# A change to a kernel

A Trainium2 kernel in raw Bass. Each change is traced through the code before it is run; then its result is given, and at the end why.

## The inputs

From the reference program:

~~~python
kernel_name = 'mk_sandwich_d2_jaxref_r8_217b43'
~~~

The reference program's inputs, by name, type and shape:

~~~text
L0_attn_hidden_states: float32 [2, 1024, 256]
L0_attn_Wq: float32 [2048, 256]
L0_attn_bq: float32 [2048]
L0_attn_Wk: float32 [2048, 256]
L0_attn_bk: float32 [2048]
L0_attn_Wv: float32 [2048, 256]
L0_attn_bv: float32 [2048]
L0_attn_Wo: float32 [256, 2048]
L0_attn_bo: float32 [256]
L0_ffn_w1: float32 [704, 256]
L0_ffn_w2: float32 [704, 256]
L0_ffn_w3: float32 [256, 704]
L1_attn_wq: float32 [256, 256]
L1_attn_wk: float32 [256, 64]
L1_attn_wv: float32 [256, 64]
L1_attn_wo: float32 [256, 256]
L1_ffn_w_gate: float32 [1024, 256]
L1_ffn_w_up: float32 [1024, 256]
L1_ffn_w_down: float32 [256, 1024]
~~~

## The kernel

This version passes the check below. Parts that the changes do not touch are left out, as marked.

~~~python
from contextlib import ExitStack
import concourse.bass as bass
from concourse import mybir
F32 = mybir.dt.float32
F16 = mybir.dt.float16
BF16 = mybir.dt.bfloat16
ALU = mybir.AluOpType
ACT = mybir.ActivationFunctionType
AX = mybir.AxisListType
P = 128
B, S, D = 2, 1024, 256
NT = B * S // P
TB = S // P
KT = D // P
BANK = 512
EPS = 1e-5
WSCALE = 64.0
# ... lines 18 to 22 left out
class Core:
    def __init__(self, nc, ctx):
        self.nc = nc
        self.ctx = ctx
        self.x = self.sb("x", [P, NT, D], F32)
        self.y = self.sb("y", [P, NT, D], F32)
        self.xT_hi = self.sb("xT_hi", [P, KT, B * S], F16)
        self.xT_lo = self.sb("xT_lo", [P, KT, B * S], F16)
        self.ident = self.sb("ident", [P, P], F32)
        self.ident_b = self.sb("ident_b", [P, P], BF16)
        self.ones_b = self.sb("ones_b", [P, P], BF16)
        self.ones = self.sb("ones", [P, P], F32)
        self.scale_b = self.sb("scale_b", [P, 1], BF16)
        self.mask_kq = self.sb("mask_kq", [P, P], BF16)
        self.mask_qk = self.sb("mask_qk", [P, P], BF16)
        self.sems = []
        self.passed = nc.alloc_semaphore(name="passed")
        self.psum = ctx.enter_context(nc.psum_tensor("psum", [P, 8, BANK], F32))
    def sb(self, name, shape, dt, ctx=None):
        return (ctx or self.ctx).enter_context(self.nc.sbuf_tensor(name, shape, dt))
    def sem(self, name):
        self.sems.append(self.nc.alloc_semaphore(name=name))
        return self.sems[-1]
# ... lines 46 to 52 left out
def constants(c, x_in):
    nc = c.nc
    x_loaded, filled, selected = c.sem("x_loaded"), c.sem("filled"), c.sem("selected")
    with nc.Block() as block:
# ... lines 57 to 63 left out
        def _(pool):
            for buf, value in ((c.ident, 0.0), (c.ident_b, 0.0), (c.mask_kq, 0.0), (c.mask_qk, 0.0),
                               (c.ones_b, 1.0), (c.ones, 1.0), (c.scale_b, WSCALE)):
                pool.memset(buf[:, :], value).then_inc(filled, 1)
# ... lines 68 to 76 left out
TPC = BANK // P
CHUNKS = NT // TPC
def wait(eng, sem, value):
    if not (isinstance(value, int) and value <= 0):
        eng.wait_ge(sem, value)
class Moments:
    STEPS = 9
    def __init__(self, c, name, groups, ctx, unit=1.0):
        self.c, self.groups, self.eps = c, groups, EPS * unit * unit
        sb = lambda n, *shape: c.sb(f"{name}_{n}", [P, NT, *shape], F32, ctx)
        self.stats = sb("stats", 6)
        (self.msum, self.mdif, self.sq, self.m2, self.var, self.sd, self.inv, self.quo, self.avg, self.half,
         self.rstd, self.shift) = (sb(n) for n in ("msum", "mdif", "sq", "m2", "var", "sd", "inv", "quo", "avg",
                                                   "half", "rstd", "shift"))
        self.stats_ready, self.step, self.var_ready, self.sd_ready, self.norm_ready = (
            c.sem(f"{name}_{n}") for n in ("stats_ready", "step", "var_ready", "sd_ready", "norm_ready"))
    def statistics(self, dve, src, t0, t1):
        for t in range(t0, t1):
            dve.bn_stats(self.stats[:, t, :], src[:, t:t + 1, :]).then_inc(self.stats_ready, 1)
    def then_wait(self, dve, g, k, ins):
        ins.then_inc(self.step, 1)
# ... lines 98 to 104 stand in the diff
        self.then_wait(dve, g, 3, dve.tensor_tensor(self.mdif[:, t0:t1], mean(0), mean(1), ALU.subtract))
        dve.tensor_scalar(self.m2[:, t0:t1], self.m2[:, t0:t1], 1.0 / D, self.eps, ALU.mult, ALU.add).then_inc(self.step, 1)
        self.then_wait(dve, g, 5, dve.tensor_tensor(self.sq[:, t0:t1], self.mdif[:, t0:t1], self.mdif[:, t0:t1], ALU.mult))
        dve.scalar_tensor_tensor(out=self.var[:, t0:t1], in0=self.sq[:, t0:t1], scalar=0.25, in1=self.m2[:, t0:t1],
                                 op0=ALU.mult, op1=ALU.add).then_inc(self.var_ready, 1)
    def root(self, act, g):
        t0, t1 = self.groups[g]
        act.wait_ge(self.var_ready, g + 1)
        act.activation(self.sd[:, t0:t1], self.var[:, t0:t1], ACT.Sqrt).then_inc(self.sd_ready, 1)
    def normaliser(self, dve, g):
        t0, t1 = self.groups[g]
        dve.wait_ge(self.var_ready, g + 1)
        dve.wait_ge(self.sd_ready, g + 1)
        self.then_wait(dve, g, 6, dve.reciprocal(self.inv[:, t0:t1], self.sd[:, t0:t1]))
        self.then_wait(dve, g, 7, dve.tensor_tensor(self.quo[:, t0:t1], self.var[:, t0:t1], self.inv[:, t0:t1], ALU.mult))
        self.then_wait(dve, g, 8, dve.tensor_tensor(self.avg[:, t0:t1], self.quo[:, t0:t1], self.sd[:, t0:t1], ALU.add))
        self.then_wait(dve, g, 9, dve.reciprocal(self.half[:, t0:t1], self.avg[:, t0:t1]))
        dve.scalar_tensor_tensor(out=self.shift[:, t0:t1], in0=self.msum[:, t0:t1], scalar=-1.0, in1=self.half[:, t0:t1],
                                 op0=ALU.mult, op1=ALU.mult).then_inc(self.norm_ready, 1)
        dve.tensor_scalar(self.rstd[:, t0:t1], self.half[:, t0:t1], 2.0, None, ALU.mult).then_inc(self.norm_ready, 1)
class Extra:
    sync = gpsimd_first = lambda self, eng: None
class Loads(Extra):
    def __init__(self, loads):
        self.sync = loads
def norm_and_turn(c, name, extra):
    FIRST = TPC
    NP = NT // 2
    with ExitStack() as ctx:
        xn = c.sb(f"{name}_xn", [P, 4, 2, D], F32, ctx)
        norm = Moments(c, name, [(0, FIRST), (FIRST, NT)], ctx)
        xn_ready, turned, hi_ready, lo_ready = (
            c.sem(f"{name}_{n}") for n in ("xn_ready", "turned", "hi_ready", "lo_ready"))
# ... lines 138 to 141 left out
        with c.nc.Block() as block:
# ... lines 143 to 149 left out
            def _(dve):
                def low(m):
                    dve.wait_ge(hi_ready, m + 1)
                    dve.tensor_tensor(c.xT_lo[:, :, pair(m)], bank(m), c.xT_hi[:, :, pair(m)], ALU.subtract).then_inc(lo_ready, 1)
# ... lines 154 to 164 left out
            def _(act):
                def scale(m):
                    act.wait_ge(norm.norm_ready, 2 if 2 * m < FIRST else 4)
                    wait(act, turned, m - 3)
                    for t in (2 * m, 2 * m + 1):
                        act.activation(xn[:, m % 4, t % 2:t % 2 + 1, :], c.x[:, t:t + 1, :], ACT.Identity,
                                       bias=norm.shift[:, t:t + 1], scale=norm.rstd[:, t:t + 1]).then_inc(xn_ready, 1)
# ... lines 172 to 179 left out
                norm.root(act, 1)
                for m in range(2, NP + 1):
                    if m < NP:
                        scale(m)
# ... lines 184 to 186 left out
            def _(pe):
                for m in range(NP):
                    pe.wait_ge(xn_ready, 2 * m + 2)
# ... lines 190 to 192 left out
                                                xn[:, m % 4, j, k * P:(k + 1) * P], c.ident[:, :])
                    last.then_inc(turned, 1)
def program(nc, ins, out):
    with ExitStack() as ctx:
        c = Core(nc, ctx)
# ... lines 198 to 206 stand in the diff
            def with_weights(loads):
                norm_and_turn(c, "mid2", Loads(lambda sp: (loads(sp), raw.load(sp))))
            attention_1(c, ins, with_weights)
            c.end_phase()
            normed_ffn(c, "f1", HighLow(c, raw, wctx), 1.0, 1.0 / WSCALE, False, out)
def spans(lo, hi):
    while lo < hi:
# ... lines 214 to 220 stand in the diff
    BLOCKS = [t + 1 for t in ORDER]
    CHUNKS_AT = [0, 2, 3, 5, 6, 8, 9, 11]
    NC = 12
    SPLIT_AT = {1: 1, 0: 2, 2: 3}
    W_SCALE = (WSCALE * 16 * float(HD0) ** -0.5, WSCALE, WSCALE)
    w_in = [ins[f"L0_attn_W{n}"].rearrange("(k p) o -> p k o", p=P) for n in "qkv"]
# ... lines 227 to 230 left out
    with ExitStack() as ctx:
        sb = lambda n, shape, dt=F32: c.sb(f"a0_{n}", shape, dt, ctx)
        sem = lambda n: c.sem(f"a0_{n}")
# ... lines 234 to 236 left out
        wo_raw = sb("wo_raw", [P, H0, D])
        wo_hi, wo_lo = sb("wo_hi", [P, H0, D], F16), sb("wo_lo", [P, H0, D], F16)
        bias, head_bias = sb("bias", [P, 2, H0]), sb("head_bias", [P, 2])
# ... lines 240 to 249 left out
        scaled = sem("scaled")
        tables, w_loaded, wo_loaded, bias_loaded = sem("tables"), sem("w_loaded"), sem("wo_loaded"), sem("bias_loaded")
        whi_ready, wlo_ready, bias_ready = sem("whi_ready"), sem("wlo_ready"), sem("bias_ready")
        wohi_ready, wo_ready = sem("wohi_ready"), sem("wo_ready")
        row_made, row_ready, const_made, const_ready = (sem(n) for n in ("row_made", "row_ready", "const_made", "const_ready"))
        proj_made, lin_ready, cos_ready = sem("proj_made"), sem("lin_ready"), sem("cos_ready")
        swapped = [sem(f"swapped{i}") for i in range(2)]
        sin_done, rope_ready, rhi_ready, qk_ready = sem("sin_done"), sem("rope_ready"), sem("rhi_ready"), sem("qk_ready")
        vals_made, vhi_ready, v_ready = sem("vals_made"), sem("vhi_ready"), sem("v_ready")
# ... lines 259 to 261 left out
        rsum_ready, out_made, y_done = sem("rsum_ready"), sem("out_made"), sem("y_done")
# ... lines 263 to 277 left out
        def exists(u):
            return not isinstance(u, int) or 0 <= u < NU
# ... lines 280 to 304 left out
        with nc.Block() as block:
# ... lines 306 to 329 left out
            def _(pool):
                pool.wait_ge(scaled, 2)
                def turn(v, i):
                    n, ch = 4 * v + i, i % 2
                    pool.wait_ge(swapped[ch], 32 * (2 * v + i // 2) + 32)
                    pool.tensor_tensor(swp[:, ch, :], swp[:, ch, :], sin[:, (i % 2) * BANK:(i % 2 + 1) * BANK], ALU.mult).then_inc(sin_done, 1)
                    pool.wait_ge(sin_done, n + 1)
                    pool.wait_ge(cos_ready, n + 1)
                    wait(pool, qk_ready, n - 1)
                    pool.tensor_tensor(rope[:, ch, :], swp[:, ch, :], cosd[:, ch, :], ALU.add).then_inc(rope_ready, 1)
                def low(v, b, i):
                    n, (j, ch) = 4 * v + i, PROJ[i]
                    tok = slice(ch * BANK, (ch + 1) * BANK)
                    pool.wait_ge(rhi_ready, n + 1)
                    pool.tensor_tensor(lo[j][:, b, tok], rope[:, ch, :], hi[j][:, b, tok], ALU.subtract).then_inc(qk_ready, 1)
                def target(v, b):
                    turn(v, 0)
                    turn(v, 1)
                    low(v, b, 0)
                    turn(v, 2)
                    low(v, b, 1)
                    turn(v, 3)
                    low(v, b, 2)
                    low(v, b, 3)
                target(0, 0)
                target(1, 1)
# ... lines 356 to 361 stand in the diff
                    j, ch = PROJ[i]
                    pe.wait_ge(wlo_ready, 3 * h + SPLIT_AT[j])
                    tok = slice(b * S + ch * BANK, b * S + (ch + 1) * BANK)
                    terms = [(w_hi, c.xT_hi), (w_hi, c.xT_lo), (w_lo, c.xT_hi)]
                    for n, (a, m, k) in enumerate([(a, m, k) for k in range(KT) for a, m in terms]):
# ... lines 367 to 407 left out
                def context(u, b, p):
# ... lines 409 to 413 left out
                    for at, j0, j1 in chunks(p):
                        pe.wait_ge(pt_lo_done, NC * u + at + 1)
                        for j in range(j0, j1):
                            cols = slice(j * P, (j + 1) * P)
# ... lines 418 to 511 left out
            def _(act):
# ... lines 513 to 540 left out
                def exponent(u, b, p):
                    act.wait_ge(max_done, 8 * u + p + 1)
                    act.activation(prob[p % 2][:, (p // 2) % 2, 0:BLOCKS[p] * P], scores_row(p), ACT.Exp,
                                   bias=nmax[:, b, p:p + 1], accum_out=rowsum[:, b, p:p + 1]).then_inc(exp_done, 1)
                def context_hi(u, b, g):
                    act.wait_ge(ctx_made, 8 * u + 4 * g + 4)
                    wait(act, out_made, 4 * (u - 1) + 2 * g + 2)
                    act.activation(ctx_hi[:, g, :], c.psum[:, 5, :], ACT.Copy).then_inc(ctx_hi_done, 1)
                def unit(h, b):
                    u = 2 * h + b
                    for p in range(TB):
# ... lines 552 to 578 left out
                            vals_hi(u + 1, 1 - b, 0)
                        if p == 3 and exists(u + 1):
                            vals_hi(u + 1, 1 - b, 1)
                            rope_hi(u + 1, 1 - b, 3)
                        if p == 6 and exists(u + 2):
# ... lines 584 to 589 stand in the diff
                for table in (cos, sin):
                    act.activation(table[:, :], table[:, :], ACT.Copy, scale=1.0 / (4 * WSCALE)).then_inc(scaled, 1)
                linear(0, 0, 0)
                linear(0, 0, 1)
                linear(0, 0, 2)
# ... lines 595 to 601 left out
                act.activation(wo_hi[:, :, :], wo_raw[:, :, :], ACT.Copy, scale=WSCALE).then_inc(wohi_ready, 1)
# ... lines 603 to 608 left out
                rope_hi(1, 1, 0)
                act.wait_ge(const_made, 1)
                act.activation(const_y[:, :], c.psum[:, 4, 0:D], ACT.Copy, scale=WSCALE).then_inc(const_ready, 1)
                act.activation(c.y[:, TB + 2:TB + 6, :], c.psum[:, 4, 0:D].unsqueeze(1).broadcast_to([P, 4, D]),
                               ACT.Copy, scale=WSCALE).then_inc(const_ready, 1)
# ... lines 614 to 619 stand in the diff
                dve.wait_ge(bias_loaded, 32)
                def weight_lo(h, j):
                    dve.wait_ge(whi_ready, 3 * h + SPLIT_AT[j])
                    dve.scalar_tensor_tensor(out=w_lo[:, j, :, :], in0=w_raw[:, j, :, :], scalar=W_SCALE[j], in1=w_hi[:, j, :, :],
                                             op0=ALU.mult, op1=ALU.subtract).then_inc(wlo_ready, 1)
                def bias_of(h):
                    at = slice(h, h + 1) if isinstance(h, int) else bass.ds(h, 1)
                    dve.tensor_scalar(head_bias[:, 0:1], bias[:, 0, at], W_SCALE[0], None, ALU.mult)
                    dve.tensor_scalar(head_bias[:, 1:2], bias[:, 1, at], W_SCALE[1], None, ALU.mult).then_inc(bias_ready, 1)
                def cosine(v, h, i):
# ... lines 630 to 632 left out
                    wait(dve, rope_ready, n - 1)
                    dve.scalar_tensor_tensor(out=cosd[:, ch, :], in0=work(PROJ_SLOT[i], 0, BANK), scalar=head_bias[:, j:j + 1],
                                             in1=cos[:, ch * BANK:(ch + 1) * BANK], op0=ALU.add, op1=ALU.mult).then_inc(cos_ready, 1)
                def vals_lo(v, b, i):
                    dve.wait_ge(vhi_ready, 2 * v + i + 1)
                    dve.scalar_tensor_tensor(out=v_lo[:, b, 4 * i:4 * i + 4, :],
                                             in0=work(VALS_SLOT[i], 0, BANK).rearrange("p (t n) -> p t n", t=4), scalar=1.0 / WSCALE,
                                             in1=v_hi[:, b, 4 * i:4 * i + 4, :], op0=ALU.mult, op1=ALU.subtract).then_inc(v_ready, 1)
                def add_out(u, h, b, i):
# ... lines 642 to 650 left out
                    last.then_inc(y_done, 1)
                def turned_lo(u, b, p):
                    for at, j0, j1 in chunks(p):
                        dve.wait_ge(pt_hi_done, NC * u + at + 1)
                        cols = slice(j0 * P, j1 * P)
# ... lines 656 to 665 left out
                def unit(h, b):
                    u = 2 * h + b
                    for p in range(TB):
# ... lines 669 to 697 left out
                        if p == 5 and exists(u + 2):
                            cosine(u + 2, h + 1, 1)
                        if p == 6:
                            add_out(u, h, b, 0)
                            if exists(u + 2):
# ... lines 703 to 708 stand in the diff
                for i in range(4):
                    cosine(0, 0, i)
                vals_lo(0, 0, 0)
                vals_lo(0, 0, 1)
                dve.wait_ge(wohi_ready, 1)
                dve.scalar_tensor_tensor(out=wo_lo[:, :, :], in0=wo_raw[:, :, :], scalar=WSCALE, in1=wo_hi[:, :, :],
                                         op0=ALU.mult, op1=ALU.subtract).then_inc(wo_ready, 1)
                dve.wait_ge(row_made, 1)
                dve.tensor_tensor(const_row[:, :], c.psum[0:1, 5, 0:D], bias_o[:, :], ALU.add).then_inc(row_ready, 1)
# ... lines 718 to 720 left out
                maximum(0, 0, 1)
                cosine(1, 0, 2)
                turned_lo(0, 0, 0)
                maximum(0, 0, 2)
                dve.wait_ge(const_ready, 2)
# ... lines 726 to 731 stand in the diff
        self.tiles = -(-width // P)
        self.cols = self.tiles * D
        self.buf = c.sb(f"{name}_raw", [P, 3, self.cols], F32, ctx)
        self.loaded = c.nc.alloc_semaphore(name=f"{name}_loaded")
        self.landed = 64 if width % P else 48
    def pieces(self, piece):
        half = self.tiles // 2 * P
        return [[(0, slice(0, half)), (1, slice(0, half))], [(0, slice(half, self.tiles * P)), (1, slice(half, self.tiles * P))],
                [(2, slice(0, D))]][piece]
    def view(self, buf, j):
        return buf[:, j, :].rearrange("p (k n) -> p k n", k=KT if j < 2 else self.tiles)
    def load(self, sp):
        full, rest = self.width // P, self.width % P
        for j in range(3):
            dst, src = self.view(self.buf, j), self.ins_w[j]
# ... lines 747 to 752 left out
            for to, data in pieces:
                sp.dma_start(to, data).then_inc(self.loaded, 16)
class LoadPadded(Extra):
    def __init__(self, c, raw, loads):
        self.c, self.raw, self.loads = c, raw, loads
        self.padded = c.sem(f"{raw.name}_padded")
    def sync(self, sp):
        self.loads(sp)
        sp.wait_ge(self.padded, 3)
    def gpsimd_first(self, pool):
        raw = self.raw
# ... lines 764 to 789 stand in the diff
            dve.wait_ge(self.total_ready, 1)
            dve.tensor_scalar(self.gam[:, :], self.total, 1.0 / (self.raw.width * D), self.W_EPS, ALU.mult, ALU.add).then_inc(self.thr, 1)
            dve.wait_ge(self.thr, 1)
            dve.tensor_scalar(self.pos[:, :], self.gam[:, :], 0.5, None, ALU.mult).then_inc(self.thr, 1)
            dve.tensor_scalar(self.neg[:, :], self.gam[:, :], -0.5, None, ALU.mult).then_inc(self.thr, 1)
            dve.wait_ge(self.thr, 3)
        for n, (j, cols) in enumerate(self.raw.pieces(piece)):
            dve.tensor_scalar(self.raw.view(self.below, j)[:, :, cols], self.raw.view(self.raw.buf, j)[:, :, cols],
                              self.neg[:, j:j + 1], None, ALU.is_lt).then_inc(self.below_ready, 1)
            dve.wait_ge(self.below_ready, 2 * piece + n + 1)
            dve.scalar_tensor_tensor(out=self.raw.view(self.ternary, j)[:, :, cols], in0=self.raw.view(self.raw.buf, j)[:, :, cols],
                                     scalar=self.pos[:, j:j + 1], in1=self.raw.view(self.below, j)[:, :, cols],
                                     op0=ALU.is_gt, op1=ALU.subtract).then_inc(self.ready, 1)
class HighLow:
    def __init__(self, c, raw, ctx):
        self.c, self.raw = c, raw
        self.part = [c.sb(f"w_{n}", [P, 3, raw.cols], F16, ctx) for n in ("hi", "lo")]
        self.parts = [[raw.view(part, j) for part in self.part] for j in range(3)]
        self.hi_made, self.ready = (c.sem(n) for n in ("w_hi_made", "w_lo_made"))
    def scalar(self, act, piece):
        if piece == 0:
            act.wait_ge(self.raw.loaded, self.raw.landed)
        for j, cols in self.raw.pieces(piece):
            act.activation(self.parts[j][0][:, :, cols], self.raw.view(self.raw.buf, j)[:, :, cols], ACT.Copy,
                           scale=WSCALE).then_inc(self.hi_made, 1)
    def tensor(self, pe):
        pass
    def vector(self, dve, piece):
        for n, (j, cols) in enumerate(self.raw.pieces(piece)):
# ... lines 819 to 831 stand in the diff
        sig, gate = sb("sig", [P, 2, BANK]), sb("gate", [P, 2, BANK])
# ... lines 833 to 840 stand in the diff
        gate_made, up_made, sig_ready, gate_ready, hid_ready, hid_hi, hid_lo = (
            sem(n) for n in ("gate_made", "up_made", "sig_ready", "gate_ready", "hid_ready", "hid_hi", "hid_lo"))
        down_made, y_ready, e_normed, e_scaled, e_added, stored = (
            sem(n) for n in ("down_made", "y_ready", "e_normed", "e_scaled", "e_added", "stored"))
        def hidden(j, s):
            return c.psum[:, 2 * j + s % 2, :]
        with c.nc.Block() as block:
            @block.tensor
            def _(pe):
                def turn(ch):
                    for g in range(2):
                        pe.wait_ge(xn_ready, TPC * ch + 2 * g + 2)
                        wait(pe, lo_ready, 2 * (ch - 1) + g + 1)
# ... lines 854 to 858 left out
                def gate_up(ch, ht):
# ... lines 860 to 862 left out
                    if ch == 0 and ht in (0, HT // 2):
                        pe.wait_ge(weights.ready, 2 if ht == 0 else 4)
                    wait(pe, hid_ready, s - 1)
# ... lines 866 to 871 left out
                def down(ch):
                    if ch == 0:
                        pe.wait_ge(weights.ready, 5)
                    for t in range(TPC):
                        if t % 2 == 0:
                            wait(pe, y_ready, 2 * (ch - 1) + t // 2 + 1)
                        for ht in range(HT):
                            if t == 0:
                                pe.wait_ge(hid_lo, ch * HT + ht + 1)
                            for n, (wi, xi) in enumerate(TERMS):
                                last = pe.matmul(c.psum[:, 4 + t // 2, t % 2 * D:t % 2 * D + D],
                                                 hidT[xi][:, ch % 2, ht, t * P:(t + 1) * P], w_parts[2][wi][:, ht, :],
                                                 start=(ht == 0 and n == 0), stop=(ht == HT - 1 and n == len(TERMS) - 1))
                        if t % 2 == 1:
                            last.then_inc(down_made, 1)
                weights.tensor(pe)
                turn(0)
                for ch in range(CHUNKS):
                    for ht in range(HT):
                        gate_up(ch, ht)
                        if ht == 1 and ch >= 1:
                            down(ch - 1)
                        if ht == TURN_AT[ch] and ch + 1 < CHUNKS:
# ... lines 895 to 897 left out
            def _(act):
                def scale_y():
                    act.wait_ge(y_norm.norm_ready, 2)
                    for t in range(TPC):
# ... lines 902 to 912 stand in the diff
                        act.wait_ge(turned, m + 1)
                        act.activation(c.xT_hi[:, :, m * 2 * P:(m + 1) * 2 * P],
                                       c.psum[:, 6 + g, :].rearrange("p (k n) -> p k n", k=KT), ACT.Copy).then_inc(hi_ready, 1)
                def sigmoid(s):
                    act.wait_ge(gate_made, s + 1)
                    wait(act, hid_ready, s - 1)
                    act.activation(sig[:, s % 2, :], hidden(0, s), ACT.Sigmoid, scale=unscale).then_inc(sig_ready, 1)
                def hidden_high(s):
                    ch, ht = s // HT, s % HT
                    act.wait_ge(hid_ready, s + 1)
                    if ht == 0:
# ... lines 924 to 943 stand in the diff
                        s = ch * HT + ht
# ... lines 945 to 952 stand in the diff
                            scale_x(ch + 1)
                        if ht == 1 and ch >= 1:
                            result(ch - 1)
                        if ht == TURN_AT[ch] and ch + 1 < CHUNKS:
                            high(ch + 1)
                hidden_high(NS - 1)
                e_norm.root(act, CHUNKS - 2)
                result(CHUNKS - 1)
                e_norm.root(act, CHUNKS - 1)
                act.wait_ge(e_norm.norm_ready, 2 * CHUNKS)
                for t in range(NT - TPC, NT):
                    act.activation(c.y[:, t:t + 1, :], c.y[:, t:t + 1, :], ACT.Identity, bias=e_norm.shift[:, t:t + 1],
                                   scale=e_norm.rstd[:, t:t + 1]).then_inc(e_normed, 1)
# ... lines 966 to 974 stand in the diff
                    e_norm.variance(dve, ch)
                def low(ch):
                    for g in range(2):
                        m = 2 * ch + g
                        dve.wait_ge(hi_ready, m + 1)
                        dve.tensor_tensor(c.xT_lo[:, :, m * 2 * P:(m + 1) * 2 * P],
                                          c.psum[:, 6 + g, :].rearrange("p (k n) -> p k n", k=KT),
                                          c.xT_hi[:, :, m * 2 * P:(m + 1) * 2 * P], ALU.subtract).then_inc(lo_ready, 1)
                def product(s):
                    dve.wait_ge(sig_ready, s + 1)
                    g = sig[:, s % 2, :]
                    if not sigmoid_only:
                        dve.scalar_tensor_tensor(out=gate[:, s % 2, :], in0=hidden(0, s), scalar=unscale * unscale,
                                                 in1=g, op0=ALU.mult, op1=ALU.mult).then_inc(gate_ready, 1)
# ... lines 989 to 991 left out
                    wait(dve, hid_lo, s - 1)
                    dve.tensor_tensor(hid[:, s % 2, :], hidden(1, s), g, ALU.mult).then_inc(hid_ready, 1)
                def hidden_low(s):
                    ch, ht = s // HT, s % HT
# ... lines 996 to 1011 stand in the diff
                        s = ch * HT + ht
# ... lines 1013 to 1022 stand in the diff
                            low(ch + 1)
                        if ht == 3 and ch == 0:
                            weights.vector(dve, 2)
                        if ht == 3 and ch >= 1:
                            e_variance(ch - 1)
                hidden_low(NS - 1)
                e_norm.normaliser(dve, CHUNKS - 2)
                e_variance(CHUNKS - 1)
                e_norm.normaliser(dve, CHUNKS - 1)
            @block.gpsimd
            def _(pool):
                def add_y(t):
# ... lines 1035 to 1049 stand in the diff
                        pool.wait_ge(e_norm.norm_ready, 2 * (t // TPC) + 2)
                        pool.wait_ge(xn_ready, t + TPC)
                    pool.tensor_scalar(c.y[:, t:t + 1, :], c.y[:, t:t + 1, :], e_norm.rstd[:, t:t + 1], e_norm.shift[:, t:t + 1],
                                       ALU.mult, ALU.add).then_inc(e_scaled, 1)
                    pool.wait_ge(e_scaled, t + 1)
                    add_end(t)
                for t in range(TPC):
                    pool.wait_ge(e_normed, t + 1)
                    add_end(NT - TPC + t)
                pool.wait_ge(e_added, NT)
            if out is not None:
                @block.sync
                def _(sp):
                    ov = out.rearrange("b (t p) d -> p (b t) d", p=P)
                    for ch in range(CHUNKS):
                        sp.wait_ge(e_added, TPC * (ch + 1))
                        tiles = slice(TPC * ch, TPC * (ch + 1))
                        sp.dma_start(ov[:, tiles, :], c.x[:, tiles, :]).then_inc(stored, 16)
                    sp.wait_ge(stored, 16 * CHUNKS)
def attention_1(c, ins, before):
# ... lines 1070 to 1076 left out
    with ExitStack() as ctx:
        sb = lambda n, shape, dt=F32: c.sb(f"a1_{n}", shape, dt, ctx)
        sem = lambda n: c.sem(f"a1_{n}")
# ... lines 1080 to 1100 left out
        with ExitStack() as pctx:
# ... lines 1102 to 1109 left out
            loaded, consts, zeroed, lined = sem("loaded"), sem("consts"), sem("zeroed"), sem("lined")
# ... lines 1111 to 1122 left out
            with nc.Block() as block:
# ... lines 1124 to 1146 left out
                def _(act):
# ... lines 1148 to 1158 left out
                    for half in range(2):
                        act.wait_ge(v_made, half + 1)
                        act.activation(v_all[:, half * 8:half * 8 + 8, :],
                                       c.psum[:, 6 + half, :].rearrange("p (t o) -> p t o", t=8), ACT.Copy,
                                       scale=1.0 / WSCALE).then_inc(v_done, 1)
# ... lines 1164 to 1202 left out
                def _(dve):
# ... lines 1204 to 1214 left out
                    def turn_job(ch, cb, m):
                        rows, pos = 64 if jobs[m][0] == "k" else P, slice(cb * BANK, (cb + 1) * BANK)
# ... lines 1217 to 1275 left out
        WORK = [job for job in JOBS if job[0] not in "XC"]
# ... lines 1277 to 1281 left out
        with ExitStack() as actx:
# ... lines 1283 to 1298 left out
            with nc.Block() as block:
# ... lines 1300 to 1307 left out
                def _(pe):
                    def work_free(job):
                        n = WORK.index(job)
                        if n >= 3:
                            before = WORK[n - 3]
# ... lines 1313 to 1401 left out
                def _(dve):
# ... lines 1403 to 1416 left out
                    def maxima(w, half):
                        cols = slice(half * BANK, (half + 1) * BANK)
# ... lines 1419 to 1492 left out
        return np.arange(S, dtype=np.float32)[:, None] * inv_freq[None, :]
# ... lines 1494 to 1539 left out
~~~

## The check

Each version is built for the chip and then run in the instruction-level simulator with its race detector on. The run must end, and the outputs must be finite and agree with the reference within bounds. A version can fail by a data race, a semaphore race, a deadlock, NaN or inf, wrong values, a read of memory that it has not written, or a refusal by the build. The simulator fills memory that was never written with NaN and refuses most reads of bytes that still belong to an earlier tile. The race detector takes semaphore waits and drains, with what follows from them, as order. Queue order serves between TensorE's matmuls and transposes, except in the row-tile case below; on another engine it does not order a compute instruction's write after an earlier compute instruction's read, whatever the distance. It also counts as data races, when nothing orders them, two engines on one PSUM bank and 32-partition quadrant, reads included; two matmuls from different row tiles of one tiling mode into one bank and quadrant; and two Pool instructions in which different Q7 cores both read or both write the same 16 partitions, the cores being counted from each operand's start partition. A wait on an engine's compute instruction covers its earlier compute instructions. Most reads of SBUF or PSUM bytes last written under another tensor's name are refused, padding included.

## Change 1, to the kernel above

~~~diff
--- before.py
+++ after.py
@@ -98,7 +98,7 @@
         dve.wait_ge(self.step, g * self.STEPS + k)
     def variance(self, dve, g):
         t0, t1 = self.groups[g]
-        dve.wait_ge(self.stats_ready, t1)
+        dve.wait_ge(self.stats_ready, t1 - self.groups[0][0])
         mean, square = (lambda h: self.stats[:, t0:t1, 1 + 3 * h]), (lambda h: self.stats[:, t0:t1, 2 + 3 * h])
         dve.tensor_tensor(self.msum[:, t0:t1], mean(0), mean(1), ALU.add).then_inc(self.step, 1)
         dve.tensor_tensor(self.m2[:, t0:t1], square(0), square(1), ALU.add).then_inc(self.step, 1)
@@ -198,9 +198,10 @@
         constants(c, ins["L0_attn_hidden_states"])
         with ExitStack() as wctx:
             raw = RawWeights(c, "f0", F0, [ins[f"L0_ffn_w{j}"] for j in (1, 2, 3)], wctx)
-            attention_0(c, ins, lambda loads: norm_and_turn(c, "in", LoadPadded(c, raw, loads)), raw)
+            lead = FirstBatch(c, raw, wctx)
+            attention_0(c, ins, lambda loads: norm_and_turn(c, "in", LoadPadded(c, raw, loads)), raw, lead)
             c.end_phase()
-            normed_ffn(c, "f0", Ternary(c, raw, wctx), WSCALE, 1.0, True)
+            normed_ffn(c, "f0", Ternary(c, raw, lead.mag, wctx), WSCALE, 1.0, True, lead=lead)
         c.end_phase()
         with ExitStack() as wctx:
             raw = RawWeights(c, "f1", F1, [ins[f"L1_ffn_w_{n}"] for n in ("gate", "up", "down")], wctx)
@@ -214,7 +215,7 @@
         end = min(hi, (lo // BANK + 1) * BANK)
         yield lo, end
         lo = end
-def attention_0(c, ins, before, raw):
+def attention_0(c, ins, before, raw, lead):
     nc = c.nc
     NU = 2 * H0
     ORDER = [7, 0, 6, 1, 5, 2, 4, 3]
@@ -356,6 +357,7 @@
                 with pool.Fori(1, H0) as h:
                     target(2 * h, 0)
                     target(2 * h + 1, 1)
+                lead.gpsimd(pool)
             @block.tensor
             def _(pe):
                 def proj(v, h, b, i):
@@ -584,6 +586,8 @@
                             linear(u + 2, h + 1, 2)
                         if p == 7 and exists(u + 2):
                             rope_hi(u + 2, b, 0)
+                        if not exists(u + 1):
+                            lead.scalar(act, p, wo_raw[:, 0:raw.cols // D, :].rearrange("p h d -> p (h d)"))
                 for j in (1, 0, 2):
                     weight_hi(0, j)
                 act.wait_ge(tables, 48)
@@ -614,6 +618,7 @@
                 turned_hi(0, 0, 0)
                 exponent(0, 0, 2)
                 units(act, unit)
+                lead.scalar_last(act)
             @block.vector
             def _(dve):
                 dve.wait_ge(scaled, 2)
@@ -703,6 +708,10 @@
                                 cosine(u + 2, h + 1, 2)
                         if p == 7:
                             add_out(u, h, b, 1)
+                        if not exists(u + 1):
+                            if p == 1:
+                                dve.wait_ge(y_done, 4 * u)
+                            lead.vector(dve, p)
                 bias_of(0)
                 for j in (1, 0, 2):
                     weight_lo(0, j)
@@ -726,6 +735,7 @@
                 units(dve, unit)
                 add_out(NU - 1, H0 - 1, 1, 2)
                 add_out(NU - 1, H0 - 1, 1, 3)
+                lead.vector_last(dve)
 class RawWeights:
     def __init__(self, c, name, width, ins_w, ctx):
         self.name, self.width, self.ins_w = name, width, ins_w
@@ -764,26 +774,60 @@
         for j in range(3):
             buf = raw.view(raw.buf, j)
             pool.memset(buf[:, :, raw.width:raw.tiles * P] if j < 2 else buf[:, raw.width // P, :], 0.0).then_inc(self.padded, 1)
+class FirstBatch:
+    TILES = TB
+    def __init__(self, c, raw, ctx):
+        self.c, self.raw = c, raw
+        self.y_norm = Moments(c, "lead_y", [(0, TB)], ctx, WSCALE)
+        self.x_norm = Moments(c, "lead_x", [(0, TPC)], ctx)
+        self.mag = c.sb("q_mag", [P, 3], F32, ctx)
+        self.y_scaled, self.x_added, self.mag_ready = (c.sem(n) for n in ("lead_y_scaled", "lead_x_added", "lead_mag_ready"))
+    def vector(self, dve, p):
+        if p == 1:
+            self.y_norm.statistics(dve, self.c.y, 0, TB)
+            self.y_norm.variance(dve, 0)
+        if p == 3:
+            self.y_norm.normaliser(dve, 0)
+    def vector_last(self, dve):
+        dve.wait_ge(self.x_added, TPC)
+        self.x_norm.statistics(dve, self.c.x, 0, TPC)
+        self.x_norm.variance(dve, 0)
+        self.x_norm.normaliser(dve, 0)
+    def scalar(self, act, p, scrap):
+        if p == 2:
+            self.y_norm.root(act, 0)
+        if p in (4, 5, 6):
+            j = p - 4
+            if j == 0:
+                act.wait_ge(self.raw.loaded, self.raw.landed)
+            wait(act, self.mag_ready, j)
+            act.activation(scrap, self.raw.buf[:, j, :], ACT.Abs, accum_out=self.mag[:, j:j + 1]).then_inc(self.mag_ready, 1)
+    def scalar_last(self, act):
+        self.x_norm.root(act, 0)
+        act.wait_ge(self.mag_ready, 3)
+    def gpsimd(self, pool):
+        y, x = self.c.y, self.c.x
+        pool.wait_ge(self.y_norm.norm_ready, 2)
+        for t in range(TB):
+            pool.tensor_scalar(y[:, t:t + 1, :], y[:, t:t + 1, :], self.y_norm.rstd[:, t:t + 1], self.y_norm.shift[:, t:t + 1],
+                               ALU.mult, ALU.add).then_inc(self.y_scaled, 1)
+            pool.wait_ge(self.y_scaled, t + 1)
+            pool.tensor_tensor(x[:, t:t + 1, :], x[:, t:t + 1, :], y[:, t:t + 1, :], ALU.add).then_inc(self.x_added, 1)
+        pool.wait_ge(self.x_added, TB)
 class Ternary:
     W_EPS = 1e-8
-    def __init__(self, c, raw, ctx):
-        self.c, self.raw = c, raw
+    def __init__(self, c, raw, mag, ctx):
+        self.c, self.raw, self.mag = c, raw, mag
         self.total = c.psum[:, 4, 0:3]
-        self.scrap = c.sb("scrap", [P, raw.cols], F32, ctx)
-        self.mag, self.gam, self.pos, self.neg = (c.sb(f"q_{n}", [P, 3], F32, ctx) for n in ("mag", "gam", "pos", "neg"))
+        self.gam, self.pos, self.neg = (c.sb(f"q_{n}", [P, 3], F32, ctx) for n in ("gam", "pos", "neg"))
         self.below = c.sb("below", [P, 3, raw.cols], F16, ctx)
         self.ternary = c.sb("ternary", [P, 3, raw.cols], F16, ctx)
         self.parts = [[raw.view(self.ternary, j)] for j in range(3)]
-        self.mag_ready, self.total_ready, self.thr, self.below_ready, self.ready = (
-            c.sem(n) for n in ("mag_ready", "total_ready", "thr", "below_ready", "q_ready"))
-    def scalar(self, act, j):
-        if j == 0:
-            act.wait_ge(self.raw.loaded, self.raw.landed)
-        wait(act, self.mag_ready, j)
-        act.activation(self.scrap[:, :], self.raw.buf[:, j, :], ACT.Abs,
-                       accum_out=self.mag[:, j:j + 1]).then_inc(self.mag_ready, 1)
+        self.total_ready, self.thr, self.below_ready, self.ready = (
+            c.sem(n) for n in ("total_ready", "thr", "below_ready", "q_ready"))
+    def scalar(self, act, piece):
+        pass
     def tensor(self, pe):
-        pe.wait_ge(self.mag_ready, 3)
         pe.matmul(self.total, self.c.ones[:, :], self.mag[:, :], start=True, stop=True).then_inc(self.total_ready, 1)
     def vector(self, dve, piece):
         if piece == 0:
@@ -819,13 +863,15 @@
             dve.wait_ge(self.hi_made, 2 * piece + n + 1)
             dve.scalar_tensor_tensor(out=self.parts[j][1][:, :, cols], in0=self.raw.view(self.raw.buf, j)[:, :, cols], scalar=WSCALE,
                                      in1=self.parts[j][0][:, :, cols], op0=ALU.mult, op1=ALU.subtract).then_inc(self.ready, 1)
-def normed_ffn(c, name, weights, y_unit, unscale, sigmoid_only, out=None):
+def normed_ffn(c, name, weights, y_unit, unscale, sigmoid_only, out=None, lead=None):
     HT = weights.raw.tiles
     NS = CHUNKS * HT
     TURN_AT = [HT - 2] + [2] * (CHUNKS - 1)
     w_parts = weights.parts
     TERMS = [(wi, xi) for wi in range(len(w_parts[0])) for xi in range(2) if wi + xi <= 1]
     by_chunk = [(TPC * ch, TPC * ch + TPC) for ch in range(CHUNKS)]
+    DONE = lead.TILES if lead else 0
+    X0 = 1 if lead else 0
     with ExitStack() as ctx:
         sb = lambda n, shape, dt=F32: c.sb(f"{name}_{n}", shape, dt, ctx)
         sem = lambda n: c.sem(f"{name}_{n}")
@@ -833,8 +879,8 @@
         hid = sb("hid", [P, 2, BANK])
         hidT = [sb(f"hidT{i}", [P, 2, HT, BANK], F16) for i in range(2)]
         xn = sb("xn", [P, 2, TPC, D])
-        y_norm = Moments(c, f"{name}_y", [(0, NT // 2), (NT // 2, NT)], ctx, y_unit)
-        x_norm = Moments(c, f"{name}_x", by_chunk, ctx)
+        y_norm = Moments(c, f"{name}_y", [(0, NT // 2), (NT // 2, NT)][X0:], ctx, y_unit)
+        x_norm = Moments(c, f"{name}_x", by_chunk[X0:], ctx)
         e_norm = Moments(c, f"{name}_e", by_chunk, ctx)
         y_normed, y_scaled, x_added = sem("y_normed"), sem("y_scaled"), sem("x_added")
         xn_ready, turned, hi_ready, lo_ready = (sem(n) for n in ("xn_ready", "turned", "hi_ready", "lo_ready"))
@@ -902,11 +948,13 @@
                         act.activation(c.y[:, t:t + 1, :], c.y[:, t:t + 1, :], ACT.Identity, bias=y_norm.shift[:, t:t + 1],
                                        scale=y_norm.rstd[:, t:t + 1]).then_inc(y_normed, 1)
                 def scale_x(ch):
-                    act.wait_ge(x_norm.norm_ready, 2 * ch + 2)
+                    norm = lead.x_norm if ch < X0 else x_norm
+                    if norm is x_norm:
+                        act.wait_ge(x_norm.norm_ready, 2 * (ch - X0) + 2)
                     wait(act, turned, 2 * (ch - 1))
                     for t in range(TPC * ch, TPC * ch + TPC):
                         act.activation(xn[:, ch % 2, t % TPC:t % TPC + 1, :], c.x[:, t:t + 1, :], ACT.Identity,
-                                       bias=x_norm.shift[:, t:t + 1], scale=x_norm.rstd[:, t:t + 1]).then_inc(xn_ready, 1)
+                                       bias=norm.shift[:, t:t + 1], scale=norm.rstd[:, t:t + 1]).then_inc(xn_ready, 1)
                 def high(ch):
                     for g in range(2):
                         m = 2 * ch + g
@@ -924,20 +972,23 @@
                         wait(act, down_made, 2 * (ch - 1))
                     act.activation(hidT[0][:, ch % 2, ht, :], hid[:, s % 2, :], ACT.Copy).then_inc(hid_hi, 1)
                 def result(ch):
-                    act.wait_ge(x_added, TPC * ch + TPC)
+                    wait(act, x_added, TPC * ch + TPC - DONE)
                     for i in range(2):
                         act.wait_ge(down_made, 2 * ch + i + 1)
                         t = TPC * ch + 2 * i
                         act.activation(c.y[:, t:t + 2, :], c.psum[:, 4 + i, :].rearrange("p (j n) -> p j n", j=2), ACT.Copy,
                                        scale=unscale).then_inc(y_ready, 1)
                 weights.scalar(act, 0)
-                y_norm.root(act, 0)
-                scale_y()
+                if not lead:
+                    y_norm.root(act, 0)
+                    scale_y()
                 weights.scalar(act, 1)
                 weights.scalar(act, 2)
-                x_norm.root(act, 0)
+                if not lead:
+                    x_norm.root(act, 0)
                 scale_x(0)
-                y_norm.root(act, 1)
+                if not lead:
+                    y_norm.root(act, 1)
                 high(0)
                 for ch in range(CHUNKS):
                     for ht in range(HT):
@@ -945,8 +996,10 @@
                         sigmoid(s)
                         if s >= 1:
                             hidden_high(s - 1)
+                        if lead and ch == 0 and ht == 2:
+                            y_norm.root(act, 0)
                         if ht == 0 and ch + 1 < CHUNKS:
-                            x_norm.root(act, ch + 1)
+                            x_norm.root(act, ch + 1 - X0)
                         if ht == 0 and ch >= 2:
                             e_norm.root(act, ch - 2)
                         if ht == 1 and ch + 1 < CHUNKS:
@@ -966,9 +1019,9 @@
             @block.vector
             def _(dve):
                 def x_variance(ch):
-                    dve.wait_ge(x_added, TPC * ch + TPC)
+                    wait(dve, x_added, TPC * ch + TPC - DONE)
                     x_norm.statistics(dve, c.x, TPC * ch, TPC * ch + TPC)
-                    x_norm.variance(dve, ch)
+                    x_norm.variance(dve, ch - X0)
                 def e_variance(ch):
                     dve.wait_ge(y_ready, 2 * ch + 2)
                     e_norm.statistics(dve, c.y, TPC * ch, TPC * ch + TPC)
@@ -996,16 +1049,20 @@
                     dve.wait_ge(hid_hi, s + 1)
                     dve.tensor_tensor(hidT[1][:, ch % 2, ht, :], hid[:, s % 2, :], hidT[0][:, ch % 2, ht, :],
                                       ALU.subtract).then_inc(hid_lo, 1)
-                y_norm.statistics(dve, c.y, 0, NT // 2)
-                y_norm.variance(dve, 0)
-                y_norm.normaliser(dve, 0)
-                y_norm.statistics(dve, c.y, NT // 2, NT)
-                x_variance(0)
-                x_norm.normaliser(dve, 0)
-                y_norm.variance(dve, 1)
-                weights.vector(dve, 0)
-                low(0)
-                y_norm.normaliser(dve, 1)
+                if lead:
+                    weights.vector(dve, 0)
+                    low(0)
+                else:
+                    y_norm.statistics(dve, c.y, 0, NT // 2)
+                    y_norm.variance(dve, 0)
+                    y_norm.normaliser(dve, 0)
+                    y_norm.statistics(dve, c.y, NT // 2, NT)
+                    x_variance(0)
+                    x_norm.normaliser(dve, 0)
+                    y_norm.variance(dve, 1)
+                    weights.vector(dve, 0)
+                    low(0)
+                    y_norm.normaliser(dve, 1)
                 weights.vector(dve, 1)
                 for ch in range(CHUNKS):
                     for ht in range(HT):
@@ -1013,10 +1070,15 @@
                         product(s)
                         if s >= 1:
                             hidden_low(s - 1)
+                        if lead and ch == 0 and ht == 1:
+                            y_norm.statistics(dve, c.y, NT // 2, NT)
+                            y_norm.variance(dve, 0)
+                        if lead and ch == 0 and ht == 3:
+                            y_norm.normaliser(dve, 0)
                         if ht == 0 and ch + 1 < CHUNKS:
                             x_variance(ch + 1)
                         if ht == 1 and ch + 1 < CHUNKS:
-                            x_norm.normaliser(dve, ch + 1)
+                            x_norm.normaliser(dve, ch + 1 - X0)
                         if ht == 1 and ch >= 2:
                             e_norm.normaliser(dve, ch - 2)
                         if ht == TURN_AT[ch] and ch + 1 < CHUNKS:
@@ -1035,15 +1097,17 @@
                     pool.tensor_tensor(c.x[:, t:t + 1, :], c.x[:, t:t + 1, :], c.y[:, t:t + 1, :], ALU.add).then_inc(x_added, 1)
                 def add_end(t):
                     pool.tensor_tensor(c.x[:, t:t + 1, :], c.x[:, t:t + 1, :], c.y[:, t:t + 1, :], ALU.add).then_inc(e_added, 1)
-                for t in range(TPC):
-                    pool.wait_ge(y_normed, t + 1)
-                    add_y(t)
-                for t in range(TPC, NT):
+                if not lead:
+                    for t in range(TPC):
+                        pool.wait_ge(y_normed, t + 1)
+                        add_y(t)
+                scaled_first = DONE or TPC
+                for t in range(scaled_first, NT):
                     if t == NT // 2:
-                        pool.wait_ge(y_norm.norm_ready, 4)
+                        pool.wait_ge(y_norm.norm_ready, 4 - 2 * X0)
                     pool.tensor_scalar(c.y[:, t:t + 1, :], c.y[:, t:t + 1, :], y_norm.rstd[:, t:t + 1], y_norm.shift[:, t:t + 1],
                                        ALU.mult, ALU.add).then_inc(y_scaled, 1)
-                    pool.wait_ge(y_scaled, t - TPC + 1)
+                    pool.wait_ge(y_scaled, t - scaled_first + 1)
                     add_y(t)
                 for t in range(NT - TPC):
                     if t % TPC == 0:
~~~

### Trace

1. Hunks in order.
 - `variance`: the wait on `stats_ready` becomes `t1 - self.groups[0][0]`.
 - `program`: builds `FirstBatch` in `wctx` before `attention_0` and hands it to `attention_0` and `normed_ffn`.
 - `attention_0`: adds `lead.gpsimd` after the Pool targets. It adds `lead.scalar` (scrap in `wo_raw`) and `lead.vector` in units with `not exists(u + 1)`, and `lead.scalar_last` and `lead.vector_last` at the queue ends.
 - `FirstBatch`: two `Moments`, `q_mag`, three semaphores. It touches y and x tiles 0..7 and `raw.buf`.
 - `Ternary`: loses `scrap`, its Abs pass and the PE wait on `mag_ready`.
 - `normed_ffn`: `DONE` = 8 and `X0` = 1 with lead. Groups become `[X0:]`, waits are shifted, and prologues on ACT, DVE and Pool are cut.

2. Statistics counts. Lead y: group (0, 8), 8 increments, wait 8 - 0. Lead x: (0, 4), wait 4. f0 y: groups `[(8, 16)]`, 8 increments, wait 16 - 8 = 8. f0 x: (4,8), (8,12), (12,16), waits 4, 8, 12 after 4, 8, 12 increments. For f1 and "in" the first start is 0, so nothing moves. Each count matches exactly.

3. `step` counts in a g = 0 group: msum 1, m2 2, mdif 3 with its wait 3, scaled m2 4, sq 5 with its wait, then 6 to 9 in `normaliser`. The new single-group instances all use g = 0, and f0's x groups use `ch - X0` = 0, 1, 2. Each increment meets its wait.

4. Are y tiles 0..7 final when lead reads them? In the last unit u = NU-1 is b = 1, so batch 0 ended with unit NU-2. `add_out` ends in `last.then_inc(y_done, 1)`, four per unit, and DVE runs `dve.wait_ge(y_done, 4 * u)` before `bn_stats`. That covers every `add_out` of units 0..NU-2. The calls for i = 2, 3 of the previous unit lie in left-out lines of the p loop; a call after p = 1 would hang here, but the deciding lines are not printed. The DVE RAW on y is closed by the wait.

5. Pool rewrites y 0..7 in place and adds into x. It first runs `pool.wait_ge(self.y_norm.norm_ready, 2)`, which covers DVE's `bn_stats` reads, since a wait on an engine's compute instruction covers its earlier compute instructions. `y_scaled` t+1 stands between the scaling and the add. Unit NU-1 is batch 1, so its `add_out` should target the upper tiles, as `const_y` and `TB + 2` suggest; the body is left out. x was last read by ACT in the earlier `norm_and_turn` block. The operands are SBUF fp32, legal for Pool, and no PSUM is involved.

6. Cycle in the last unit? The lead's part of DVE p = 1 blocks only on `y_done` and its own steps. ACT p = 2 waits `var_ready` 1, issued by DVE at p = 1. DVE p = 3 waits `sd_ready` 1, issued by ACT at the end of its p = 2. The ACT prologue ends at `exponent(0, 0, 2)` and the DVE prologue at `maximum(0, 0, 2)`, so ACT's p = 2 needs roughly DVE's p = 2 maximum, which precedes DVE's p = 3 block. Pool has finished its targets before `lead.gpsimd`. At the tail: DVE `x_added` 4 from Pool, ACT `var_ready` from DVE, DVE `sd_ready` from ACT. No circle appears.

7. `wo_raw` as scrap. Its readers include ACT's `wo_hi` copy and DVE's `wo_lo`. DVE waits `wohi_ready`, then reads, then issues the maxima, and ACT waits `max_done` before each `exponent`. Hence both reads are ordered before ACT's write at p = 4, ACT's own read through DVE. The three scrap writes are separated by `wait(act, self.mag_ready, j)`. The slice needs tiles ≤ H0, and both constants are in left-out lines. If H0 were smaller the slice would not fit; nothing printed shows that.

8. Who writes `raw.buf` before the Abs reads? Padding: Pool memsets in `norm_and_turn`, with `sp.wait_ge(self.padded, 3)`. Data: `RawWeights.load` increments `loaded`, and ACT waits `landed` = 64 or 48. The f0 call of `load` is not printed, `raw` being an argument of `attention_0`, so its place on the SP queue cannot be read. ACT's wait orders the read wherever it stands.

9. Lead semaphores come from `c.sem` before `before` runs. Could a clear hit them midway? `tables` and `w_loaded` are also `c.sem` names made in `attention_0`, their loads go out inside `before(loads)`, and `act.wait_ge(tables, 48)` comes in the main block. A clear between would strand that wait, so none happens there. After `c.end_phase()` no lead semaphore is waited on: `scale_x(0)` skips its wait when `norm` is the lead's, and the Ternary `tensor` wait is gone.

10. With those waits removed, what orders the data across the phase? ACT ends with `act.wait_ge(self.mag_ready, 3)` and Pool with `x_added` TB. The last DVE writes, x_norm `shift` and `rstd`, have no waiter, and ACT reads them in the next block. The body of `end_phase` is left out. In the passing code `add_out(NU - 1, H0 - 1, 1, 3)` is the final DVE line printed in that block, and the end of the block or of the phase likely supplies completion for DVE. The printed lines show no gap peculiar to the new writes, though this closure rests on that inference.

11. f0 prologue. PE: the total matmul into bank 4 reads `q_mag`, completed per step 10. DVE waits `total_ready`, then runs `low(0)` on `hi_ready` 1, 2. ACT: `scale_x(0)`, `high(0)`. PE turns on `xn_ready` 2, 4. `weights.vector(dve, 1)` brings `ready` to 4. The chain runs. Bank 4 is reused by `down(0)` only after `weights.ready` 5, past the gam read.

12. f0 loop, ch = 0. ht 0: `x_variance(1)` waits 8 - 8 = 0, skipped; tiles 4..7 were finished by Pool's `x_added` 8 wait. ACT `x_norm.root(act, 0)`. ht 1: DVE product(1), hidden_low(0), y stats and variance, then x normaliser 0; ACT `scale_x(1)` waits 2. ht 2: ACT y root on `var_ready` 1. ht 3: DVE y normaliser on `sd_ready` 1. Each awaited item is issued on the other queue ahead of its own block.

13. Pool: starts at t = 8, waits `norm_ready` 4 - 2 = 2 and `y_scaled` 1..8, and raises `x_added` 1..8. `x_variance(2)` waits 4, `x_variance(3)` 8. `result`: ch 0 and 1 skip (-4, 0) because y 0..7 were consumed last phase; ch 2 waits 4, ch 3 waits 8. That protects y 8..15 before ACT overwrites it. DVE's reads of y 8..15 precede Pool through `norm_ready`. `add_end` keeps its `xn_ready` wait.

14. Values: the lead y norm takes unit `WSCALE`, as f0's `y_unit`; the x norm takes unit 1. Magnitudes cover the same `raw.buf` columns. Without lead, `scaled_first` = TPC and every expression reduces to the former one.

15. Space: each `Moments` is 384 + 12·64 = 1152 bytes, so lead adds about 2.3 KB during attention, while f0 loses `scrap`. The attention total cannot be formed. Thirteen more semaphores are small against the 256 on the core, of which some are reserved.

16. Weighing: no fault is certain. The riskiest new access is Pool's in-place rewrite of y 0..7 and x beside the running last unit, closed by `dve.wait_ge(y_done, 4 * u)` and `pool.wait_ge(self.y_norm.norm_ready, 2)`. The remaining doubt lies in left-out lines: H0 against tiles, the place of `add_out` 3, and the phase end. The forecast is a pass.

Verdict before the run: it passes the check (chance of passing: 82 in 100).

### Result

The version passed the check. It also gave the right result on a Trainium2 chip.

## Why change 1 passed

A near version failed with a data race:

~~~text
RaceCondition: Single-core race (core 0)
READ(y) without proper synchronization with prior op WRITE(y) which is DVE instruction #1322, but this READ is only synchronized with DVE instructions through #1317.
Prior Instruction I-4397 : DVE TensorScalarPtr out=[dt.float32@y_set+512:[[4096, 128], [1, 256]]] in=[dt.float32@psum_set+3840:[[4096, 128], [1, 256]], dt.float32@a0_rsum_set+5:[[16, 128], [1, 1]], dt.float32@y_set+512:[[4096, 128], [1, 256]]] op0=AluOpType.mult reverse0=False op1=AluOpType.add reverse1=False apply_transpose=False is_tensor_scalar_addr=False is_scalar_tensor_tensor=True is_tensor_tensor_scan=False negate_second_output=False  update:S[a0_y_done]++1
[cut]
~~~

From that version to this one:

~~~diff
--- before.py
+++ after.py
@@ -710,4 +710,6 @@
                             add_out(u, h, b, 1)
                         if not exists(u + 1):
+                            if p == 1:
+                                dve.wait_ge(y_done, 4 * u)
                             lead.vector(dve, p)
                 bias_of(0)
@@ -986,6 +988,7 @@
                     x_norm.root(act, 0)
                 scale_x(0)
+                if not lead:
+                    y_norm.root(act, 1)
                 high(0)
-                y_norm.root(act, 1 - X0)
                 for ch in range(CHUNKS):
                     for ht in range(HT):
@@ -994,4 +997,6 @@
                         if s >= 1:
                             hidden_high(s - 1)
+                        if lead and ch == 0 and ht == 2:
+                            y_norm.root(act, 0)
                         if ht == 0 and ch + 1 < CHUNKS:
                             x_norm.root(act, ch + 1 - X0)
@@ -1048,7 +1053,4 @@
                     weights.vector(dve, 0)
                     low(0)
-                    y_norm.statistics(dve, c.y, NT // 2, NT)
-                    y_norm.variance(dve, 0)
-                    y_norm.normaliser(dve, 0)
                 else:
                     y_norm.statistics(dve, c.y, 0, NT // 2)
@@ -1069,4 +1071,9 @@
                         if s >= 1:
                             hidden_low(s - 1)
+                        if lead and ch == 0 and ht == 1:
+                            y_norm.statistics(dve, c.y, NT // 2, NT)
+                            y_norm.variance(dve, 0)
+                        if lead and ch == 0 and ht == 3:
+                            y_norm.normaliser(dve, 0)
                         if ht == 0 and ch + 1 < CHUNKS:
                             x_variance(ch + 1)
~~~

The riskiest read is the new `bn_stats` of y tiles 0 to 7 in the last unit, on the same engine that has just accumulated into them. `add_out` writes y and ends in `last.then_inc(y_done, 1)`, four times per unit. In unit `u` = `NU-1`, which is batch 1, `dve.wait_ge(y_done, 4 * u)` covers every `add_out` of the units before it, including the last ones of batch 0.

The near version lacked that wait. Its message shows a DVE write at `y_set+512`, which is tile 2 (512/256), fed from `psum_set+3840` (bank 7, column 256) and updating `a0_y_done`. The read of y was synchronised only through DVE instruction #1317, while the write is #1322. The reader is not named; it is likely the lead's `bn_stats` at p = 1, the place where the first listed hunk adds the wait.

The deciding rule is that DVE queue order does not make a read after a write safe. The VectorE page of the Trainium skill says so, with stale reads measured on trn2, and the message agrees.

Pool's later in-place scaling of y is held back by `pool.wait_ge(self.y_norm.norm_ready, 2)`. The near version was not run on a chip.

The trace in hindsight. The forecast was right. Step 4 decided it: it named the DVE read after write on y and closed it with `dve.wait_ge(y_done, 4 * u)`, the line the near version lacked.

`FirstBatch` adds 2·5 + 3 = 13 semaphores during attention; `Ternary` drops `mag_ready` in the phase after.

Steps 4, 5, 7, 8, 9 and 10 rested partly on left-out lines: the place of `add_out` 2 and 3, its target tiles, `H0` against the tiles, the f0 load, the clears and `end_phase`. The pass settles these doubts for the simulator, and the chip run gave the right result.

To carry over. When a change adds a DVE read of a buffer that earlier DVE instructions accumulate into, look for a wait on the last writer's semaphore and recount its value; VectorE queue order does not cover a read after a write.
